# Gated decay linear attention block with a routed LoRA feed-forward layer

A Trainium2 kernel in raw Bass, and a series of changes to it. Each change is traced through the code, then its result is given.

The kernel runs eight groups of four heads; each head projects query, key and gate (values once per group), forms decayed scores per batch, applies them to the values and gates the result. Operands are split into a high and a low FP32R part: the scalar engine copies the high part (`wh`, `xh`, `sh`, `yh`), the vector engine subtracts to get the low part, and the tensor engine adds three products with `mm3`. Weight chunks arrive by DMA into five `raw` slots and are split into ten `wh`/`wl` slots, and the eight PSUM banks hold projections (0 to 3), scores and attention (4 to 7), the groups' output tiles (6 and 7) and, at the end, the tail's output and FFN tiles. After the groups a tail finishes the output projection, applies the RMS scale, the residual, a layer norm, the router with its LoRA experts, and a second layer norm. Each engine has its own instruction stream, and counted semaphores alone order them.

## The inputs

The reference program's inputs, by name, type and shape:

~~~text
L0_attn_hidden_states: float32 [4, 256, 512]
L0_attn_qkv_w: float32 [12288, 512]
L0_attn_out_w: float32 [512, 4096]
L0_attn_gate_w: float32 [4096, 512]
L0_attn_norm_w: float32 [4096]
L0_ffn_base_W: float32 [512, 512]
L0_ffn_base_b: float32 [512]
L0_ffn_router_W: float32 [15, 512]
L0_ffn_router_b: float32 [15]
L0_ffn_A: float32 [8, 16, 512]
L0_ffn_B: float32 [8, 512, 16]
L0_ffn_expert_map: int32 [15]
~~~

## The kernel

This version passes the check below.

~~~python
import numpy as np
import concourse.bass as bass
from concourse import mybir
from concourse.alu_op_type import AluOpType as ALU
from contextlib import ExitStack
FP32 = mybir.dt.float32
FP32R = mybir.dt.float32r
I32 = mybir.dt.int32
ACT = mybir.ActivationFunctionType
AX = mybir.AxisListType
P = 128
BATCH, SEQ, HID = 4, 256, 512
TOK = BATCH * SEQ
TT = TOK // P
HEADS, BLOCK = 32, 32
KT = HID // P
HG = 4
GROUPS = HEADS // HG
W = 512
SC = SEQ + P
NEXP, NROUTE, RANK = 8, 15, 16
AR = NEXP * RANK + 16
SCALING = 2.0
EPS = 1e-5
CHUNKS = (["q", "k", "v", "v", "v", "v", "g"] + ["q", "k", "o", "o", "o", "o", "g"]
          + ["q", "k", "g"] + ["q", "k", "g"])
NCH = len(CHUNKS)
QCH = [0, 7, 14, 17]
KCH = [1, 8, 15, 18]
GCH = [6, 13, 16, 19]
VCH, OCH = 2, 9
AHEAD = 10
RAW = 5
XCH = 2 * KT
TAIL_OCH, BASECH, BCH = 0, 4, 8
CONSTS = 7
NSTREAM = GROUPS * NCH + AHEAD
PROJ = ["q"] * 2 + ["k"] * 2 + ["v"] * TT + ["g"] * 2 + (["q"] * 2 + ["k"] * 2 + ["g"] * 2) * 3
NPROJ = len(PROJ)
NSILU = sum(j != "g" for j in PROJ)
NGATE = NPROJ - NSILU
QJOB, KJOB, GJOB, VJOB = [0, 14, 20, 26], [2, 16, 22, 28], [12, 18, 24, 30], 4
DVE_X = 3
TAIL_BANK = [4, 5, 2, 3, 0, 1, 6, 7]
def silu_no(i):
    return sum(j != "g" for j in PROJ[:i])
def gate_no(i):
    return sum(j == "g" for j in PROJ[:i])
def build(nc, stream, xt, x, decay, norm_w, base_b, lora_router, router_b, expert_map, ident_in, ones_in, fresh_in, out):
    ctx = ExitStack()
    with ctx:
        def sb(name, shape, dt=FP32):
            return ctx.enter_context(nc.sbuf_tensor(name, shape, dt))
        def sem(name):
            return ctx.enter_context(nc.semaphore(name))
        raw = sb("raw", [P, RAW, W])
        wh = sb("wh", [P, AHEAD, W], FP32R)
        wl = sb("wl", [P, AHEAD, W], FP32R)
        xh = sb("xh", [P, KT, TOK], FP32R)
        xl = sb("xl", [P, KT, TOK], FP32R)
        q2 = sb("q2", [P, 2, TOK], FP32R)
        qh, ql = q2[:, 0, :], q2[:, 1, :]
        kh = sb("kh", [P, TOK], FP32R)
        kl = sb("kl", [P, TOK], FP32R)
        vh = sb("vh", [P, TT, W], FP32R)
        vl = sb("vl", [P, TT, W], FP32R)
        s2 = sb("s2", [P, 2, BATCH, SC], FP32R)
        sh, sl = s2[:, 0, :, :], s2[:, 1, :, :]
        yh = sb("yh", [P, HG, TOK], FP32R)
        yl = sb("yl", [P, HG, TOK], FP32R)
        sig = sb("sig", [P, 2, W])
        gate = sb("gate", [P, 2, W])
        sfull = sb("sfull", [P, 2, W])
        sq = sb("sq", [P, 2, W])
        bb = sq[:, 0, :]
        sqacc = sb("sqacc", [P, 2, W])
        acc = sb("acc", [P, TT, HID])
        dec = sb("dec", [P, 2, SEQ])
        nw = sb("nw", [P, HEADS])
        ident = sb("ident", [P, P])
        ones = sb("ones", [P, 2])
        ar = sb("ar", [P, KT, AR])
        arh = sb("arh", [P, KT, AR], FP32R)
        arl = sb("arl", [P, KT, AR], FP32R)
        rb = sb("rb", [P, NROUTE])
        emap = sb("emap", [P, NROUTE], I32)
        fresh = sb("fresh", [P, HG * NROUTE])
        route = sb("route", [P, NEXP, NROUTE])
        rms = sb("rms", [P, TT])
        meansq = sb("meansq", [P, TT])
        warm = sb("warm", [P, TT])
        half_power = sb("half_power", [P, TT])
        stat = sb("stat", [P, 2 * TT, 6])
        mv = sb("mv", [P, 2 * TT, 2])
        var_eps = sb("var_eps", [P, 2 * TT])
        neg_mean = sb("neg_mean", [P, 2 * TT])
        rstd = sb("rstd", [P, 2 * TT])
        shift = sb("shift", [P, 2 * TT])
        prob = sb("prob", [P, HG, NROUTE])
        red = sb("red", [P, HG])
        top = sb("top", [P, HG, NEXP])
        above = sb("above", [P, HG, NROUTE])
        equal = sb("equal", [P, HG, NROUTE])
        taken = sb("taken", [P, HG, NROUTE])
        wexp = sfull[:, :, :].rearrange("p a n -> p (a n)")[:, 0:HG * NEXP * NROUTE]\
            .rearrange("p (t e i) -> p t e i", t=HG, e=NEXP)
        wsum = sb("wsum", [P, HG, NEXP])
        hw = sig[:, 0, :].rearrange("p (t n) -> p t n", t=HG)
        ps = ctx.enter_context(nc.psum_tensor("ps", [P, 8, W], FP32))
        PROJ_B, S_B, AO_B = 0, 4, 6
        x_in = [sem(f"x_in{i}") for i in range(XCH)]
        x_hi, x_lo, acc_zero = sem("x_hi"), sem("x_lo"), sem("acc_zero")
        raw_in = [sem(f"raw_in{i}") for i in range(RAW)]
        bias_in = sem("bias_in")
        dec_in = [sem(f"dec_in{i}") for i in range(2)]
        const_in = sem("const_in")
        stored = [sem(f"stored{t}") for t in range(TT)]
        split_hi, split_lo = sem("split_hi"), sem("split_lo")
        ar_hi, ar_lo = sem("ar_hi"), sem("ar_lo")
        proj_done, sig_done, silu_full = sem("proj_done"), sem("sig_done"), sem("silu_full")
        silu_hi, silu_lo, gate_done = sem("silu_hi"), sem("silu_lo"), sem("gate_done")
        s_parts = sem("s_parts")
        s_done, s_full, s_hi, s_lo = sem("s_done"), sem("s_full"), sem("s_hi"), sem("s_lo")
        att_done, sq_done, sq_added = sem("att_done"), sem("sq_done"), sem("sq_added")
        att_part, att_full = sem("att_part"), sem("att_full")
        y_full, y_hi, y_lo = sem("y_full"), sem("y_hi"), sem("y_lo")
        o_done, o_added = sem("o_done"), sem("o_added")
        ss_done, meansq_done, rms_done, power_set = sem("ss_done"), sem("meansq_done"), sem("rms_done"), sem("power_set")
        acc_scaled, x_added, dve_x_added, x1_done, stats_done = sem("acc_scaled"), sem("x_added"), sem("dve_x_added"), sem("x1_done"), sem("stats_done")
        affine_done, ln1_done, bias_added = sem("affine_done"), sem("ln1_done"), sem("bias_added")
        pool_step = sem("pool_step")
        tr_done, tr_hi, tr_lo = sem("tr_done"), sem("tr_hi"), sem("tr_lo")
        hl_done, shifted, exp_done, hw_done = sem("hl_done"), sem("shifted"), sem("exp_done"), sem("hw_done")
        ht_done, ht_hi, ht_lo = sem("ht_done"), sem("ht_hi"), sem("ht_lo")
        ffn_done, ffn_read, out_ready = sem("ffn_done"), sem("ffn_read"), sem("out_ready")
        dve_step = sem("dve_step")
        block = ctx.enter_context(nc.Block())
        def half(i):
            return slice(i * W, i * W + W)
        def tile(t):
            return slice(t * P, t * P + P)
        def att_banks(e, c0, c1):
            return ps[:, S_B + 2 * e:S_B + 2 * e + 2, c0:c1]
        def by_batch(ap):
            return ap.rearrange("p (b n) -> p b n", b=2)
        def f32(ap):
            return ap.bitcast(FP32)
        @block.sync
        def _(sp):
            def load(m):
                sp.dma_start(raw[:, m % RAW, :], stream[m]).then_inc(raw_in[m % RAW], 16)
            load(0)
            for c in range(XCH):
                sp.dma_start(acc[:, c, :], xt[c]).then_inc(x_in[c], 16)
            for m in range(1, RAW):
                load(m)
            for m in range(RAW, AHEAD):
                sp.wait_ge(split_lo, m - RAW + 1)
                load(m)
            for dst, src in ((nw[:, :], norm_w), (ident[:, :], ident_in), (ones[:, :], ones_in),
                             (rb[:, :], router_b.partition_broadcast(P)),
                             (emap[:, :], expert_map.partition_broadcast(P)), (ar[:, :, :], lora_router),
                             (fresh[:, :], fresh_in.partition_broadcast(P))):
                sp.dma_start(dst, src).then_inc(const_in, 16)
            with sp.Fori(0, GROUPS) as g:
                for j in range(NCH):
                    m0 = AHEAD + j
                    sp.wait_ge(split_lo, g * NCH + (m0 - RAW + 1))
                    src = stream[bass.ds(g * NCH + m0, 1), :, :].rearrange("a p n -> p (a n)")
                    sp.dma_start(raw[:, m0 % RAW, :], src).then_inc(raw_in[m0 % RAW], 16)
            for t in range(TT):
                m = NSTREAM + t
                if t == RAW:
                    sp.wait_ge(sq_added, 2 + 2 * HEADS)
                    sp.dma_start(bb, base_b.partition_broadcast(P)).then_inc(bias_in, 16)
                if t < RAW:
                    sp.wait_ge(split_lo, m - RAW + 1)
                else:
                    sp.wait_ge(dve_x_added, t - RAW + 1)
                sp.dma_start(raw[:, m % RAW, :], x[tile(t), :]).then_inc(raw_in[m % RAW], 16)
            for t in range(TT):
                sp.wait_ge(out_ready, t + 1)
                sp.dma_start(out[tile(t), :], acc[:, t, :]).then_inc(stored[t], 16)
            for t in range(TT):
                sp.wait_ge(stored[t], 16)
        def ffn_bank(t):
            return TAIL_BANK[t % 4 + 2]
        def hl_bank(f, b):
            return ps[:, 6 - 2 * f + b, 0:2 * AR].rearrange("p (t n) -> p t n", t=2)
        def arrived(eng, g, m0):
            eng.wait_ge(raw_in[m0 % RAW], g * (16 * NCH // RAW) + 16 * (m0 // RAW + 1))
        @block.scalar
        def _(act):
            def load_decay(h, slot):
                src = decay[bass.ds(h, 1), :, :].rearrange("a p n -> p (a n)")
                act.dma_start(dec[:, slot, :], src).then_inc(dec_in[slot], 16)
            def split_chunk(g, u):
                arrived(act, g, AHEAD + u)
                s = CHUNKS[:u].count("g")
                if CHUNKS[u] != "o":
                    jobs = {"q": QJOB[s] + 2, "k": KJOB[s] + 2, "v": VJOB + TT, "g": GJOB[s] + 2}[CHUNKS[u]]
                    act.wait_ge(proj_done, g * NPROJ + jobs)
                elif not isinstance(g, int):
                    act.wait_ge(o_done, g * TT)
                nc.scalar.activation(wh[:, u % AHEAD, :], raw[:, (AHEAD + u) % RAW, :], ACT.Copy)\
                    .then_inc(split_hi, 1)
            def front(g, i):
                n = silu_no(i)
                act.wait_ge(proj_done, g * NPROJ + (i + 1))
                if n >= 2 or not isinstance(g, int):
                    act.wait_ge(silu_lo, g * NSILU + (n - 1))
                nc.scalar.activation(sig[:, n % 2, :], ps[:, PROJ_B + i % 4, :], ACT.Sigmoid).then_inc(sig_done, 1)
            def back(g, i, dst):
                n = silu_no(i)
                act.wait_ge(silu_full, g * NSILU + (n + 1))
                nc.scalar.activation(dst, sig[:, n % 2, :], ACT.Copy).then_inc(silu_hi, 1)
            def gate_half(g, s, e):
                i = GJOB[s] + e
                act.wait_ge(proj_done, g * NPROJ + (i + 1))
                if s > 0 or not isinstance(g, int):
                    act.wait_ge(y_lo, g * (2 * HG) + (2 * (s - 1) + e + 1))
                nc.scalar.activation(gate[:, e, :], ps[:, PROJ_B + i % 4, :], ACT.Sigmoid).then_inc(gate_done, 1)
            def scores(g, s, batches):
                for b in batches:
                    act.wait_ge(s_full, g * (HG * BATCH) + (s * BATCH + b + 1))
                    nc.scalar.activation(sh[:, b, :], sfull[:, b % 2, 0:SC], ACT.Copy).then_inc(s_hi, 1)
            def attention(g, s):
                r = (s - 1) % HG
                for e in range(2):
                    act.wait_ge(att_done, g * (2 * HG) + (2 * (s - 1) + e + 1))
                    nc.scalar.activation(by_batch(sfull[:, e, 0:SEQ]), att_banks(e, SEQ, SC), ACT.Copy)\
                        .then_inc(att_part, 1)
                for e in range(2):
                    a = 2 * (s - 1) + e
                    act.wait_ge(att_full, g * (2 * HG) + (a + 1))
                    if a >= 2 or not isinstance(g, int) or g > 0:
                        act.wait_ge(sq_added, g * (2 * HG) + (a + 1))
                    nc.scalar.activation(by_batch(sq[:, e, :]), att_banks(e, 0, SEQ), ACT.Square).then_inc(sq_done, 1)
                for e in range(2):
                    act.wait_ge(y_full, g * (2 * HG) + (2 * (s - 1) + e + 1))
                    nc.scalar.activation(yh[:, r, half(e)], gate[:, e, :], ACT.Copy).then_inc(y_hi, 1)
            def group(g, first):
                for s in range(HG):
                    q, k = QJOB[s], KJOB[s]
                    front(g, q)
                    front(g, q + 1)
                    back(g, q, qh[:, half(0)])
                    front(g, k)
                    back(g, q + 1, qh[:, half(1)])
                    front(g, k + 1)
                    back(g, k, kh[:, half(0)])
                    back(g, k + 1, kh[:, half(1)])
                    if s == 0 and first:
                        for m in range(GCH[0], AHEAD):
                            split_first(m)
                    if s < 2:
                        split_chunk(g, QCH[s])
                        split_chunk(g, KCH[s])
                    if s > 0 or not first:
                        attention(g, s)
                    if s == 0:
                        for t in range(TT):
                            front(g, VJOB + t)
                            if t:
                                back(g, VJOB + t - 1, vh[:, t - 1, :])
                        back(g, VJOB + TT - 1, vh[:, TT - 1, :])
                    gate_half(g, s, 0)
                    scores(g, s, (0, 1))
                    gate_half(g, s, 1)
                    scores(g, s, (2, 3))
                    load_decay(g * HG + (s + 2), s % 2)
                    for u in [range(VCH, GCH[0]), range(OCH, GCH[1]), (QCH[2], KCH[2]), (QCH[3], KCH[3])][s]:
                        split_chunk(g, u)
                    split_chunk(g, GCH[s])
            act.wait_ge(power_set, 1)
            nc.scalar.activation(warm[:, :], half_power[:, :], ACT.Sigmoid)
            def split_first(m):
                arrived(act, 0, m)
                nc.scalar.activation(wh[:, m, :], raw[:, m % RAW, :], ACT.Copy).then_inc(split_hi, 1)
            split_first(0)
            for c in range(XCH):
                act.wait_ge(x_in[c], 16)
                nc.scalar.activation(xh[:, c % KT, half(c // KT)], acc[:, c, :], ACT.Copy).then_inc(x_hi, 1)
            load_decay(0, 0)
            load_decay(1, 1)
            for m in range(1, GCH[0]):
                split_first(m)
            group(0, True)
            with act.Fori(1, GROUPS) as g:
                group(g, False)
            attention(GROUPS, 0)
            def scale_acc(t):
                nc.scalar.activation(acc[:, t, :], acc[:, t, :], ACT.Copy, scale=rms[:, t:t + 1]).then_inc(acc_scaled, 1)
            def normalize(n, done):
                act.wait_ge(affine_done, n + 1)
                nc.scalar.activation(acc[:, n % TT, :], acc[:, n % TT, :], ACT.Identity, scale=rstd[:, n:n + 1],
                                     bias=shift[:, n:n + 1]).then_inc(done, 1)
            def transposed(t):
                act.wait_ge(tr_done, t + 1)
                nc.scalar.activation(xh[:, :, tile(t)], ps[:, 4 + t % 2, :].rearrange("p (k n) -> p k n", k=KT),
                                     ACT.Copy).then_inc(tr_hi, 1)
            def exponent(f):
                act.wait_ge(shifted, f + 1)
                nc.scalar.activation(prob[:, :, :], prob[:, :, :], ACT.Exp).then_inc(exp_done, 1)
            def lora_transposed(f):
                act.wait_ge(ht_done, f + 1)
                nc.scalar.activation(qh[:, half(f)], ps[:, 6 + f, :], ACT.Copy).then_inc(ht_hi, 1)
            nc.scalar.activation(arh[:, :, :], ar[:, :, :], ACT.Copy).then_inc(ar_hi, 1)
            act.wait_ge(rms_done, 1)
            act.wait_ge(o_added, GROUPS * TT)
            for t in range(DVE_X, TT):
                scale_acc(t)
            normalize(0, ln1_done)
            normalize(1, ln1_done)
            transposed(0)
            transposed(1)
            normalize(2, ln1_done)
            normalize(3, ln1_done)
            transposed(2)
            transposed(3)
            normalize(4, ln1_done)
            normalize(5, ln1_done)
            transposed(4)
            transposed(5)
            normalize(6, ln1_done)
            normalize(7, ln1_done)
            transposed(6)
            transposed(7)
            exponent(0)
            lora_transposed(0)
            exponent(1)
            lora_transposed(1)
            for t in range(TT):
                normalize(TT + t, out_ready)
            for i in range(2):
                act.wait_ge(dec_in[i], 16 * (HEADS // 2 + 1))
        @block.vector
        def _(dve):
            def minus(dst, full, hi):
                return nc.vector.tensor_tensor(dst, full, f32(hi), ALU.subtract)
            def split_chunk(g, u):
                dve.wait_ge(split_hi, g * NCH + (AHEAD + u + 1))
                minus(wl[:, u % AHEAD, :], raw[:, (AHEAD + u) % RAW, :], wh[:, u % AHEAD, :])\
                    .then_inc(split_lo, 1)
            def front(g, i):
                n = silu_no(i)
                dve.wait_ge(sig_done, g * NSILU + (n + 1))
                nc.vector.tensor_tensor(sig[:, n % 2, :], ps[:, PROJ_B + i % 4, :], sig[:, n % 2, :], ALU.mult)\
                    .then_inc(silu_full, 1)
            def back(g, i, hi, lo):
                n = silu_no(i)
                dve.wait_ge(silu_hi, g * NSILU + (n + 1))
                minus(lo, sig[:, n % 2, :], hi).then_inc(silu_lo, 1)
            def mask(g, s, b):
                n = s * BATCH + b
                if n >= 2 or not isinstance(g, int):
                    dve.wait_ge(s_lo, g * (HG * BATCH) + (n - 1))
                dve.wait_ge(s_done, g * (HG * BATCH) + (n + 1))
                full, part = sfull[:, b % 2, :], ps[:, S_B + b, :]
                nc.vector.tensor_tensor(full[:, SEQ:W].rearrange("p (a n) -> p a n", a=2),
                                        part[:, SEQ:W].rearrange("p (a n) -> p a n", a=2),
                                        dec[:, s % 2, 0:P].unsqueeze(1).broadcast_to([P, 2, P]), ALU.mult)
                nc.vector.tensor_tensor(full[:, 0:SEQ], part[:, 0:SEQ], dec[:, s % 2, :], ALU.mult)\
                    .then_inc(s_parts, 1)
                dve.wait_ge(s_parts, g * (HG * BATCH) + (n + 1))
                nc.vector.tensor_tensor(full[:, SEQ:SC], full[:, SEQ:SC], full[:, SC:W], ALU.add).then_inc(s_full, 1)
            def scores_lo(g, s, b):
                dve.wait_ge(s_hi, g * (HG * BATCH) + (s * BATCH + b + 1))
                minus(sl[:, b, :], sfull[:, b % 2, 0:SC], sh[:, b, :]).then_inc(s_lo, 1)
            def scores(g, s):
                dve.wait_ge(dec_in[s % 2], g * (16 * HG // 2) + 16 * (s // 2 + 1))
                if s > 0 or not isinstance(g, int):
                    dve.wait_ge(att_full, g * (2 * HG) + 2 * s)
                for b in (0, 2):
                    mask(g, s, b)
                    mask(g, s, b + 1)
                    scores_lo(g, s, b)
                    scores_lo(g, s, b + 1)
            def attention(g, s):
                r = (s - 1) % HG
                for e in range(2):
                    dve.wait_ge(att_part, g * (2 * HG) + (2 * (s - 1) + e + 1))
                    nc.vector.tensor_tensor(att_banks(e, P, SEQ), att_banks(e, P, SEQ), by_batch(sfull[:, e, 0:SEQ]),
                                            ALU.add).then_inc(att_full, 1)
                for e in range(2):
                    a = 2 * (s - 1) + e
                    dve.wait_ge(sq_done, g * (2 * HG) + (a + 1))
                    dve.wait_ge(gate_done, g * NGATE + (a + 1))
                    h = g * HG + (s - 1)
                    scale = nw[:, h:h + 1] if isinstance(h, int) else nw[:, bass.ds(h, 1)]
                    nc.vector.scalar_tensor_tensor(out=by_batch(gate[:, e, :]), in0=att_banks(e, 0, SEQ), scalar=scale,
                                                   in1=by_batch(gate[:, e, :]), op0=ALU.mult, op1=ALU.mult)\
                        .then_inc(y_full, 1)
                for e in range(2):
                    a = 2 * (s - 1) + e
                    dve.wait_ge(sq_added, g * (2 * HG) + (a + 1))
                    nc.vector.tensor_tensor(sqacc[:, e, :], sqacc[:, e, :], sq[:, e, :], ALU.add)\
                        .then_inc(sq_added, 1)
                    dve.wait_ge(y_hi, g * (2 * HG) + (a + 1))
                    minus(yl[:, r, half(e)], gate[:, e, :], yh[:, r, half(e)]).then_inc(y_lo, 1)
            def output(g, t):
                dve.wait_ge(o_done, g * TT + (t - TT + 1))
                dve.wait_ge(o_added, g * TT + (t + 1 - TT))
                nc.vector.tensor_tensor(acc[:, t, :], acc[:, t, :], ps[:, AO_B + t % 2, :], ALU.add)\
                    .then_inc(o_added, 1)
            def group(g, first):
                for s in range(HG):
                    q, k = QJOB[s], KJOB[s]
                    front(g, q)
                    front(g, q + 1)
                    back(g, q, qh[:, half(0)], ql[:, half(0)])
                    front(g, k)
                    back(g, q + 1, qh[:, half(1)], ql[:, half(1)])
                    front(g, k + 1)
                    back(g, k, kh[:, half(0)], kl[:, half(0)])
                    back(g, k + 1, kh[:, half(1)], kl[:, half(1)])
                    if s == 0 and first:
                        for m in range(GCH[0], AHEAD):
                            split_first(m)
                    if s == 1 and not first:
                        output(g, 0)
                        output(g, 1)
                    if s < 2:
                        split_chunk(g, QCH[s])
                        split_chunk(g, KCH[s])
                    if s == 1 and not first:
                        for t in range(2, TT):
                            output(g, t)
                    if s > 0 or not first:
                        attention(g, s)
                    if s == 0:
                        for t in range(TT):
                            front(g, VJOB + t)
                            if t:
                                back(g, VJOB + t - 1, vh[:, t - 1, :], vl[:, t - 1, :])
                        back(g, VJOB + TT - 1, vh[:, TT - 1, :], vl[:, TT - 1, :])
                    scores(g, s)
                    for u in [range(VCH, GCH[0]), range(OCH, GCH[1]), (QCH[2], KCH[2]), (QCH[3], KCH[3])][s]:
                        split_chunk(g, u)
                    split_chunk(g, GCH[s])
            def split_first(m):
                dve.wait_ge(split_hi, m + 1)
                minus(wl[:, m, :], raw[:, m % RAW, :], wh[:, m, :]).then_inc(split_lo, 1)
            split_first(0)
            for c in range(XCH):
                dve.wait_ge(x_hi, c + 1)
                minus(xl[:, c % KT, half(c // KT)], acc[:, c, :], xh[:, c % KT, half(c // KT)]).then_inc(x_lo, 1)
            for m in range(1, GCH[0]):
                split_first(m)
            dve.wait_ge(const_in, CONSTS * 16)
            group(0, True)
            with dve.Fori(1, GROUPS) as g:
                group(g, False)
            attention(GROUPS, 0)
            steps = [0]
            dve.wait_ge(ar_hi, 1)
            minus(arl[:, :, :], ar[:, :, :], arh[:, :, :]).then_inc(ar_lo, 1)
            def link(ins):
                steps[0] += 1
                ins.then_inc(dve_step, 1)
                dve.wait_ge(dve_step, steps[0])
            def moments(n):
                link(nc.vector.bn_stats(stat[:, n, :], acc[:, n % TT, :]))
                nc.vector.bn_aggr(mv[:, n, :], stat[:, n, :]).then_inc(stats_done, 1)
            def first_residual(t):
                dve.wait_ge(o_done, (GROUPS - 1) * TT + t + 1)
                if t < DVE_X:
                    dve.wait_ge(dve_x_added, t + 1)
                else:
                    dve.wait_ge(x_added, t + 1 - DVE_X)
                nc.vector.scalar_tensor_tensor(out=acc[:, t, :], in0=ps[:, TAIL_BANK[t], :], scalar=rms[:, t:t + 1],
                                               in1=acc[:, t, :], op0=ALU.mult, op1=ALU.add).then_inc(x1_done, 1)
                dve.wait_ge(x1_done, t + 1)
                moments(t)
            def transposed(t):
                dve.wait_ge(tr_hi, t + 1)
                minus(xl[:, :, tile(t)], ps[:, 4 + t % 2, :].rearrange("p (k n) -> p k n", k=KT),
                      xh[:, :, tile(t)]).then_inc(tr_lo, 1)
            def router(f):
                dve.wait_ge(hl_done, f + 1)
                each = [P, HG, NROUTE]
                for b in range(2):
                    lg = hl_bank(f, b)[:, :, NEXP * RANK:NEXP * RANK + NROUTE]
                    link(nc.vector.tensor_tensor(prob[:, 2 * b:2 * b + 2, :], lg,
                                                 rb[:, :].unsqueeze(1).broadcast_to([P, 2, NROUTE]), ALU.add))
                link(nc.vector.tensor_reduce(red[:, :], prob[:, :, :], AX.X, ALU.max))
                nc.vector.tensor_tensor(prob[:, :, :], prob[:, :, :], red[:, :].unsqueeze(2).broadcast_to(each),
                                        ALU.subtract).then_inc(shifted, 1)
                dve.wait_ge(exp_done, f + 1)
                link(nc.vector.tensor_reduce(red[:, :], prob[:, :, :], AX.X, ALU.add))
                link(nc.vector.reciprocal(red[:, :], red[:, :]))
                link(nc.vector.tensor_tensor(prob[:, :, :], prob[:, :, :],
                                             red[:, :].unsqueeze(2).broadcast_to(each), ALU.mult))
                for q in range(HG):
                    link(nc.vector.max(top[:, q, :], prob[:, q, :]))
                eighth = top[:, :, NEXP - 1:NEXP].broadcast_to(each)
                link(nc.vector.tensor_tensor(above[:, :, :], prob[:, :, :], eighth, ALU.is_gt))
                link(nc.vector.tensor_tensor(equal[:, :, :], prob[:, :, :], eighth, ALU.is_equal))
                link(nc.vector.tensor_reduce(red[:, :], above[:, :, :], AX.X, ALU.add))
                link(nc.vector.tensor_tensor_scan(taken[:, :, :].rearrange("p t n -> p (t n)"), fresh[:, :],
                                                  equal[:, :, :].rearrange("p t n -> p (t n)"), 0.0,
                                                  ALU.mult, ALU.add))
                link(nc.vector.tensor_tensor(taken[:, :, :], taken[:, :, :],
                                             red[:, :].unsqueeze(2).broadcast_to(each), ALU.add))
                link(nc.vector.scalar_tensor_tensor(out=equal[:, :, :], in0=taken[:, :, :], scalar=float(NEXP),
                                                    in1=equal[:, :, :], op0=ALU.is_le, op1=ALU.mult))
                link(nc.vector.tensor_tensor(above[:, :, :], above[:, :, :], equal[:, :, :], ALU.add))
                link(nc.vector.tensor_tensor(prob[:, :, :], prob[:, :, :], above[:, :, :], ALU.mult))
                link(nc.vector.tensor_tensor(wexp[:, :, :, :],
                                             prob[:, :, :].unsqueeze(2).broadcast_to([P, HG, NEXP, NROUTE]),
                                             route[:, :, :].unsqueeze(1).broadcast_to([P, HG, NEXP, NROUTE]), ALU.mult))
                link(nc.vector.tensor_reduce(wsum[:, :, :], wexp[:, :, :, :], AX.X, ALU.add))
                for b in range(2):
                    two = slice(2 * b, 2 * b + 2)
                    nc.vector.tensor_tensor(
                        hw[:, two, :].rearrange("p t (e r) -> p t e r", e=NEXP),
                        hl_bank(f, b)[:, :, 0:NEXP * RANK].rearrange("p t (e r) -> p t e r", e=NEXP),
                        wsum[:, two, :].unsqueeze(3).broadcast_to([P, 2, NEXP, RANK]), ALU.mult).then_inc(hw_done, 1)
            def lora_transposed(f):
                dve.wait_ge(ht_hi, f + 1)
                minus(ql[:, half(f)], ps[:, 6 + f, :], qh[:, half(f)]).then_inc(ht_lo, 1)
            def second_residual(t):
                dve.wait_ge(ffn_done, t + 1)
                dve.wait_ge(bias_added, t + 1)
                nc.vector.tensor_tensor(acc[:, t, :], acc[:, t, :], ps[:, ffn_bank(t), :], ALU.add).then_inc(ffn_read, 1)
            def second_moments(t):
                dve.wait_ge(ffn_read, t + 1)
                moments(TT + t)
            for e in range(NEXP):
                link(nc.vector.tensor_scalar(route[:, e, :], emap[:, :], float(e), SCALING, ALU.is_equal, ALU.mult))
            dve.wait_ge(ss_done, 1)
            nc.vector.tensor_scalar(meansq[:, :], ps[:, 7, 0:TT], 1.0 / (HEADS * P), EPS, ALU.mult, ALU.add)\
                .then_inc(meansq_done, 1)
            dve.wait_ge(rms_done, 1)
            for t in range(DVE_X):
                m = NSTREAM + t
                arrived(dve, 0, m)
                dve.wait_ge(o_added, GROUPS * TT)
                nc.vector.scalar_tensor_tensor(out=acc[:, t, :], in0=acc[:, t, :], scalar=rms[:, t:t + 1],
                                               in1=raw[:, m % RAW, :], op0=ALU.mult, op1=ALU.add).then_inc(dve_x_added, 1)
            for t in range(4):
                first_residual(t)
            transposed(0)
            transposed(1)
            first_residual(4)
            first_residual(5)
            transposed(2)
            transposed(3)
            first_residual(6)
            first_residual(7)
            for t in range(4, TT):
                transposed(t)
            router(0)
            lora_transposed(0)
            for t in range(4):
                second_residual(t)
            router(1)
            for t in range(4):
                second_moments(t)
            lora_transposed(1)
            for t in range(4, TT):
                second_residual(t)
                second_moments(t)
        @block.gpsimd
        def _(pool):
            steps = [0]
            def link(ins):
                steps[0] += 1
                ins.then_inc(pool_step, 1)
                pool.wait_ge(pool_step, steps[0])
            def affine(n):
                pool.wait_ge(stats_done, n + 1)
                nc.gpsimd.tensor_scalar(neg_mean[:, n:n + 1], mv[:, n, 0:1], -1.0, None, ALU.mult)
                link(nc.gpsimd.tensor_scalar(var_eps[:, n:n + 1], mv[:, n, 1:2], EPS, None, ALU.add))
                link(nc.gpsimd.tensor_tensor(rstd[:, n:n + 1], var_eps[:, n:n + 1], half_power[:, 0:1], ALU.pow))
                nc.gpsimd.tensor_tensor(shift[:, n:n + 1], neg_mean[:, n:n + 1], rstd[:, n:n + 1], ALU.mult)\
                    .then_inc(affine_done, 1)
            def add_x(t):
                m = NSTREAM + t
                pool.wait_ge(acc_scaled, t + 1 - DVE_X)
                arrived(pool, 0, m)
                nc.gpsimd.tensor_tensor(acc[:, t, :], acc[:, t, :], raw[:, m % RAW, :], ALU.add).then_inc(x_added, 1)
            def add_bias(t):
                pool.wait_ge(bias_in, 16)
                pool.wait_ge(tr_done, t + 1)
                nc.gpsimd.tensor_tensor(acc[:, t, :], acc[:, t, :], bb, ALU.add).then_inc(bias_added, 1)
            nc.gpsimd.memset(half_power[:, :], -0.5).then_inc(power_set, 1)
            nc.gpsimd.memset(sqacc[:, :, :], 0.0).then_inc(sq_added, 2)
            pool.wait_ge(x_lo, XCH)
            nc.gpsimd.memset(acc[:, :, :], 0.0).then_inc(o_added, TT)
            pool.wait_ge(power_set, 1)
            pool.wait_ge(const_in, CONSTS * 16)
            pool.wait_ge(meansq_done, 1)
            nc.gpsimd.tensor_tensor(rms[:, :], meansq[:, :], half_power[:, :], ALU.pow).then_inc(rms_done, 1)
            add_x(3)
            add_x(4)
            for t in range(TT):
                affine(t)
                if t + 5 < TT:
                    add_x(t + 5)
            for t in range(TT):
                add_bias(t)
            for t in range(TT):
                affine(TT + t)
        @block.tensor
        def _(pe):
            def mm3(dst, wt, mv_, start, stop):
                nc.tensor.matmul(dst, wt[0], mv_[0], start=start, stop=False)
                nc.tensor.matmul(dst, wt[0], mv_[1], start=False, stop=False)
                return nc.tensor.matmul(dst, wt[1], mv_[0], start=False, stop=stop)
            def chunk_ready(g, n):
                pe.wait_ge(split_lo, g * NCH + (n + 1))
            def bank_free(g, i):
                j, back = (i - 4, 0) if i >= 4 else (i - 4 + NPROJ, 1)
                if back and isinstance(g, int):
                    return
                if PROJ[j] == "g":
                    pe.wait_ge(gate_done, g * NGATE + (gate_no(j) + 1 - back * NGATE))
                else:
                    pe.wait_ge(silu_full, g * NSILU + (silu_no(j) + 1 - back * NSILU))
            def project(g, i, c, e, ready=None):
                bank_free(g, i)
                r = c % AHEAD
                for k in range(KT):
                    if ready is not None:
                        ready(k)
                    last = mm3(ps[:, PROJ_B + i % 4, :], (wh[:, r, tile(k)], wl[:, r, tile(k)]),
                               (xh[:, k, half(e)], xl[:, k, half(e)]), k == 0, k == KT - 1)
                last.then_inc(proj_done, 1)
            def both_halves(g, i, c):
                chunk_ready(g, c)
                project(g, i, c, 0)
                project(g, i + 1, c, 1)
            def values(g):
                for k in range(KT):
                    chunk_ready(g, VCH + k)
                for t in range(TT):
                    i = VJOB + t
                    bank_free(g, i)
                    for k in range(KT):
                        r = (VCH + k) % AHEAD
                        last = mm3(ps[:, PROJ_B + i % 4, :], (xh[:, k, tile(t)], xl[:, k, tile(t)]),
                                   (wh[:, r, :], wl[:, r, :]), k == 0, k == KT - 1)
                    last.then_inc(proj_done, 1)
            def scores(g, s, batches):
                pe.wait_ge(silu_lo, g * NSILU + (silu_no(KJOB[s] + 1) + 1))
                for b in batches:
                    if b % 2 == 0 and (s > 0 or not isinstance(g, int)):
                        pe.wait_ge(y_full, g * (2 * HG) + (2 * (s - 1) + b // 2 + 1))
                    q0 = b * SEQ
                    mm3(ps[:, S_B + b, 0:SEQ], (kh[:, q0:q0 + P], kl[:, q0:q0 + P]),
                        (qh[:, q0:q0 + SEQ], ql[:, q0:q0 + SEQ]), True, True)
                    nc.tensor.matmul(ps[:, S_B + b, SEQ:W], kh[:, q0 + P:q0 + SEQ], q2[:, :, q0 + P:q0 + SEQ],
                                     start=True, stop=False)
                    nc.tensor.matmul(ps[:, S_B + b, SEQ:SC], kl[:, q0 + P:q0 + SEQ], qh[:, q0 + P:q0 + SEQ],
                                     start=False, stop=True).then_inc(s_done, 1)
            def attention(g, s):
                r = (s - 1) % HG
                hs = slice(r * P, r * P + P)
                if s == 1:
                    pe.wait_ge(silu_lo, g * NSILU + (silu_no(VJOB + TT - 1) + 1))
                pe.wait_ge(s_lo, g * (HG * BATCH) + s * BATCH)
                for e in range(2):
                    if e and s == 1 and not isinstance(g, int):
                        pe.wait_ge(o_added, g * TT + TT)
                    for b in (2 * e, 2 * e + 1):
                        bank = ps[:, S_B + b, :]
                        mm3(bank[:, 0:SEQ], (vh[:, 2 * b, hs], vl[:, 2 * b, hs]),
                            (sh[:, b, 0:SEQ], sl[:, b, 0:SEQ]), True, False)
                        nc.tensor.matmul(bank[:, P:SC], vh[:, 2 * b + 1, hs], s2[:, :, b, SEQ:SC],
                                         start=False, stop=False, skip_group_check=True)
                        last = nc.tensor.matmul(bank[:, P:SEQ], vl[:, 2 * b + 1, hs], sh[:, b, SEQ:SC],
                                                start=False, stop=True)
                    last.then_inc(att_done, 1)
            def output(g, t):
                if t < 2:
                    pe.wait_ge(y_lo, g * (2 * HG))
                else:
                    pe.wait_ge(o_added, g * TT + (t - 1))
                for hh in range(HG):
                    r = (OCH + hh) % AHEAD
                    last = mm3(ps[:, AO_B + t % 2, :], (yh[:, hh, tile(t)], yl[:, hh, tile(t)]),
                               (wh[:, r, :], wl[:, r, :]), hh == 0, hh == HG - 1)
                last.then_inc(o_done, 1)
            def group(g, first):
                for s in range(HG):
                    if s == 0 and first:
                        chunk_ready(g, 0)
                        project(g, 0, 0, 0, ready=lambda k: pe.wait_ge(x_lo, k + 1))
                        project(g, 1, 0, 1, ready=lambda k: pe.wait_ge(x_lo, KT + k + 1))
                    else:
                        both_halves(g, QJOB[s], QCH[s])
                    both_halves(g, KJOB[s], KCH[s])
                    if s == 1 and not first:
                        chunk_ready(g, OCH + HG - 1)
                        pe.wait_ge(s_full, g * (HG * BATCH) + BATCH)
                        for t in range(TT):
                            output(g, t)
                    if s > 0 or not first:
                        attention(g, s)
                    if s == 0:
                        values(g)
                    chunk_ready(g, GCH[s])
                    project(g, GJOB[s], GCH[s], 0)
                    scores(g, s, (0, 1))
                    project(g, GJOB[s] + 1, GCH[s], 1)
                    scores(g, s, (2, 3))
            group(0, True)
            with pe.Fori(1, GROUPS) as g:
                group(g, False)
            def tail_output(t, heads):
                for hh in heads:
                    last = mm3(ps[:, TAIL_BANK[t], :], (yh[:, hh, tile(t)], yl[:, hh, tile(t)]),
                               (wh[:, TAIL_OCH + hh, :], wl[:, TAIL_OCH + hh, :]), hh == 0, hh == HG - 1)
                return last
            def sum_of_squares():
                pe.wait_ge(sq_added, 2 + 2 * HEADS)
                pe.wait_ge(y_full, 2 * HEADS)
                for t in range(TT):
                    last = nc.tensor.matmul(ps[:, 7, t:t + 1], sqacc[:, t // 4, tile(t % 4)], ones[:, 0:1],
                                            start=True, stop=True)
                last.then_inc(ss_done, 1)
            def transposed(t):
                pe.wait_ge(ln1_done, t + 1)
                if t >= 2:
                    pe.wait_ge(tr_lo, t - 1)
                for k in range(KT):
                    last = nc.tensor.transpose(ps[:, 4 + t % 2, tile(k)], acc[:, t, tile(k)], ident[:, :])
                last.then_inc(tr_done, 1)
            def router_and_lora(f):
                if f:
                    pe.wait_ge(tr_lo, TT)
                else:
                    pe.wait_ge(x1_done, TT)
                for q in range(4):
                    t = 4 * f + q
                    pe.wait_ge(tr_lo, t + 1)
                    for k in range(KT):
                        last = mm3(hl_bank(f, q // 2)[:, q % 2, :], (xh[:, k, tile(t)], xl[:, k, tile(t)]),
                                   (arh[:, k, :], arl[:, k, :]), k == 0, k == KT - 1)
                last.then_inc(hl_done, 1)
            def base(t):
                pe.wait_ge(tr_lo, t + 1)
                if t < 4:
                    pe.wait_ge(x1_done, t + 3)
                else:
                    pe.wait_ge(ffn_read, t - 3)
                for k in range(KT):
                    mm3(ps[:, ffn_bank(t), :], (xh[:, k, tile(t)], xl[:, k, tile(t)]),
                        (wh[:, BASECH + k, :], wl[:, BASECH + k, :]), k == 0, False)
            def lora(t):
                mm3(ps[:, ffn_bank(t), :], (qh[:, tile(t)], ql[:, tile(t)]), (wh[:, BCH, :], wl[:, BCH, :]),
                    False, True).then_inc(ffn_done, 1)
            def lora_transposed(f):
                pe.wait_ge(hw_done, 2 * f + 2)
                for q in range(4):
                    last = nc.tensor.transpose(ps[:, 6 + f, tile(q)], hw[:, q, :], ident[:, :])
                last.then_inc(ht_done, 1)
            pe.wait_ge(y_lo, 2 * (HEADS - 1))
            chunk_ready(GROUPS, TAIL_OCH + HG - 1)
            pe.wait_ge(silu_full, GROUPS * NSILU)
            first_heads = range(HG - 1)
            tail_output(4, first_heads)
            tail_output(5, first_heads)
            pe.wait_ge(gate_done, GROUPS * NGATE)
            tail_output(2, first_heads)
            tail_output(3, first_heads)
            attention(GROUPS, 0)
            pe.wait_ge(y_full, 2 * HEADS - 1)
            tail_output(0, first_heads)
            sum_of_squares()
            tail_output(1, first_heads)
            pe.wait_ge(y_lo, 2 * HEADS)
            for t in range(6):
                tail_output(t, [HG - 1]).then_inc(o_done, 1)
            pe.wait_ge(meansq_done, 1)
            tail_output(6, range(HG)).then_inc(o_done, 1)
            transposed(0)
            transposed(1)
            tail_output(7, range(HG)).then_inc(o_done, 1)
            pe.wait_ge(ar_lo, 1)
            chunk_ready(GROUPS, BCH)
            base(0)
            transposed(2)
            transposed(3)
            base(1)
            transposed(4)
            transposed(5)
            base(2)
            transposed(6)
            transposed(7)
            router_and_lora(0)
            base(3)
            router_and_lora(1)
            lora_transposed(0)
            pe.wait_ge(ht_lo, 1)
            for t in range(4):
                lora(t)
            for t in (4, 5, 6):
                base(t)
            lora_transposed(1)
            pe.wait_ge(ht_lo, 2)
            lora(4)
            lora(5)
            lora(6)
            base(7)
            lora(7)
def decay_tables():
    f = np.float32
    base = f(1.0 / 2.0 ** (8.0 / HEADS))
    factor = f(1.0 - 1 / (32 - 1 + 1e-05) + 1e-05)
    slope = (base ** (np.arange(HEADS, dtype=f) + f(1)) * factor).astype(np.float64)
    d = np.arange(SEQ)[None, :] - np.arange(P)[:, None]
    table = np.where(d >= 0, np.exp(-slope[:, None, None] * np.maximum(d, 0)), 0.0).astype(f)
    return np.concatenate([table, table[:2]], axis=0)
def kernel(L0_attn_hidden_states, L0_attn_qkv_w, L0_attn_out_w, L0_attn_gate_w, L0_attn_norm_w, L0_ffn_base_W,
           L0_ffn_base_b, L0_ffn_router_W, L0_ffn_router_b, L0_ffn_A, L0_ffn_B, L0_ffn_expert_map):
    from concourse import bacc
    from concourse.bass_utils import run_bass_kernel_spmd
    x = np.ascontiguousarray(L0_attn_hidden_states).reshape(TOK, HID)
    qkv = np.asarray(L0_attn_qkv_w).reshape(HEADS, 3, P, KT, P)
    gate = np.asarray(L0_attn_gate_w).reshape(HEADS, P, KT, P)
    def per_head(w):
        return w.transpose(0, 3, 2, 1).reshape(HEADS, P, W)
    wq, wk, wg = per_head(qkv[:, 0]), per_head(qkv[:, 1]), per_head(gate)
    wv = qkv[:, 2].reshape(GROUPS, HG, P, KT, P).transpose(0, 3, 4, 1, 2).reshape(GROUPS, KT, P, W)
    wo = np.asarray(L0_attn_out_w).reshape(HID, HEADS, P).transpose(1, 2, 0)
    xt = x.reshape(2, W, KT, P).transpose(0, 2, 3, 1).reshape(XCH, P, W)
    chunks = []
    for g in range(GROUPS):
        place = {"q": 0, "k": 0, "g": 0, "v": 0, "o": 0}
        for kind in CHUNKS:
            n = place[kind]
            place[kind] += 1
            if kind == "v":
                chunks.append(wv[g, n])
            elif kind == "o":
                chunks.append(wo[HG * (g - 1) + n] if g else np.zeros_like(wo[0]))
            else:
                chunks.append({"q": wq, "k": wk, "g": wg}[kind][HG * g + n])
    chunks += list(wo[HEADS - HG:])
    chunks += list(np.asarray(L0_ffn_base_W).reshape(HID, KT, P).transpose(1, 2, 0))
    chunks.append(np.asarray(L0_ffn_B).transpose(0, 2, 1).reshape(NEXP * RANK, HID))
    chunks.append(np.zeros_like(wo[0]))
    lora_router = np.zeros((P, KT, AR), np.float32)
    lora_router[:, :, :NEXP * RANK] = np.asarray(L0_ffn_A).reshape(NEXP * RANK, KT, P).transpose(2, 1, 0)
    lora_router[:, :, NEXP * RANK:NEXP * RANK + NROUTE] = \
        np.asarray(L0_ffn_router_W).reshape(NROUTE, KT, P).transpose(2, 1, 0)
    fresh = np.ones((HG, NROUTE), np.float32)
    fresh[:, 0] = 0.0
    arrays = {
        "stream": np.stack(chunks), "xt": xt, "x": x, "decay": decay_tables(),
        "norm_w": np.asarray(L0_attn_norm_w).reshape(HEADS, P).T,
        "base_b": np.asarray(L0_ffn_base_b), "lora_router": lora_router, "router_b": np.asarray(L0_ffn_router_b),
        "expert_map": np.asarray(L0_ffn_expert_map),
        "ident_in": np.eye(P, dtype=np.float32), "ones_in": np.ones((P, 2), np.float32), "fresh_in": fresh.reshape(-1),
    }
    arrays = {n: np.ascontiguousarray(a) for n, a in arrays.items()}
    nc = bacc.Bacc("TRN2", target_bir_lowering=False, num_devices=1, dynamic_dma_scratch_size=1024)
    args = {n: nc.dram_tensor(n, a.shape, mybir.dt.from_np(a.dtype), kind="ExternalInput").ap()
            for n, a in arrays.items()}
    out = nc.dram_tensor("out", (TOK, HID), FP32, kind="ExternalOutput").ap()
    build(nc, out=out, **args)
    r = run_bass_kernel_spmd(nc, [arrays], core_ids=[0])
    return r.results[0]["out"].reshape(L0_attn_hidden_states.shape)
~~~

## The check

Each version is built for the chip and then run in the instruction-level simulator with its race detector on. The run must end, and the outputs must be finite and agree with the reference within bounds. A version can fail by a data race (a PSUM bank conflict among them), a semaphore race, a deadlock, NaN or inf, wrong values, a read of memory that it has not written, or a refusal by the build. The simulator fills memory that was never written with NaN and refuses most reads of bytes that still belong to an earlier tile.

## Change 1, to the kernel above

~~~diff
--- before.py
+++ after.py
@@ -41,7 +41,7 @@
 NGATE = NPROJ - NSILU
 QJOB, KJOB, GJOB, VJOB = [0, 14, 20, 26], [2, 16, 22, 28], [12, 18, 24, 30], 4
 DVE_X = 3
-TAIL_BANK = [4, 5, 2, 3, 0, 1, 6, 7]
+TAIL_BANK = [4, 5, 0, 1, 2, 3, 6, 7]
 def silu_no(i):
     return sum(j != "g" for j in PROJ[:i])
 def gate_no(i):
@@ -183,8 +183,6 @@
                 sp.dma_start(out[tile(t), :], acc[:, t, :]).then_inc(stored[t], 16)
             for t in range(TT):
                 sp.wait_ge(stored[t], 16)
-        def ffn_bank(t):
-            return TAIL_BANK[t % 4 + 2]
         def hl_bank(f, b):
             return ps[:, 6 - 2 * f + b, 0:2 * AR].rearrange("p (t n) -> p t n", t=2)
         def arrived(eng, g, m0):
@@ -265,9 +263,8 @@
                                 back(g, VJOB + t - 1, vh[:, t - 1, :])
                         back(g, VJOB + TT - 1, vh[:, TT - 1, :])
                     gate_half(g, s, 0)
-                    scores(g, s, (0, 1))
                     gate_half(g, s, 1)
-                    scores(g, s, (2, 3))
+                    scores(g, s, range(BATCH))
                     load_decay(g * HG + (s + 2), s % 2)
                     for u in [range(VCH, GCH[0]), range(OCH, GCH[1]), (QCH[2], KCH[2]), (QCH[3], KCH[3])][s]:
                         split_chunk(g, u)
@@ -522,7 +519,7 @@
             def second_residual(t):
                 dve.wait_ge(ffn_done, t + 1)
                 dve.wait_ge(bias_added, t + 1)
-                nc.vector.tensor_tensor(acc[:, t, :], acc[:, t, :], ps[:, ffn_bank(t), :], ALU.add).then_inc(ffn_read, 1)
+                nc.vector.tensor_tensor(acc[:, t, :], acc[:, t, :], ps[:, t % 4, :], ALU.add).then_inc(ffn_read, 1)
             def second_moments(t):
                 dve.wait_ge(ffn_read, t + 1)
                 moments(TT + t)
@@ -702,9 +699,8 @@
                         values(g)
                     chunk_ready(g, GCH[s])
                     project(g, GJOB[s], GCH[s], 0)
-                    scores(g, s, (0, 1))
                     project(g, GJOB[s] + 1, GCH[s], 1)
-                    scores(g, s, (2, 3))
+                    scores(g, s, range(BATCH))
             group(0, True)
             with pe.Fori(1, GROUPS) as g:
                 group(g, False)
@@ -746,10 +742,10 @@
                 else:
                     pe.wait_ge(ffn_read, t - 3)
                 for k in range(KT):
-                    mm3(ps[:, ffn_bank(t), :], (xh[:, k, tile(t)], xl[:, k, tile(t)]),
+                    mm3(ps[:, t % 4, :], (xh[:, k, tile(t)], xl[:, k, tile(t)]),
                         (wh[:, BASECH + k, :], wl[:, BASECH + k, :]), k == 0, False)
             def lora(t):
-                mm3(ps[:, ffn_bank(t), :], (qh[:, tile(t)], ql[:, tile(t)]), (wh[:, BCH, :], wl[:, BCH, :]),
+                mm3(ps[:, t % 4, :], (qh[:, tile(t)], ql[:, tile(t)]), (wh[:, BCH, :], wl[:, BCH, :]),
                     False, True).then_inc(ffn_done, 1)
             def lora_transposed(f):
                 pe.wait_ge(hw_done, 2 * f + 2)
@@ -758,17 +754,15 @@
                 last.then_inc(ht_done, 1)
             pe.wait_ge(y_lo, 2 * (HEADS - 1))
             chunk_ready(GROUPS, TAIL_OCH + HG - 1)
-            pe.wait_ge(silu_full, GROUPS * NSILU)
+            pe.wait_ge(gate_done, GROUPS * NGATE)
             first_heads = range(HG - 1)
-            tail_output(4, first_heads)
-            tail_output(5, first_heads)
-            pe.wait_ge(gate_done, GROUPS * NGATE)
             tail_output(2, first_heads)
             tail_output(3, first_heads)
             attention(GROUPS, 0)
-            pe.wait_ge(y_full, 2 * HEADS - 1)
+            tail_output(4, first_heads)
+            tail_output(5, first_heads)
+            sum_of_squares()
             tail_output(0, first_heads)
-            sum_of_squares()
             tail_output(1, first_heads)
             pe.wait_ge(y_lo, 2 * HEADS)
             for t in range(6):
~~~

The change gives the output tiles and the FFN tiles new PSUM banks, puts the four `scores` batches after both gate halves on the scalar and tensor engines, and reorders the tail. Two things are to be checked: whether `base(t)`'s wait on `x1_done` covers the last read of bank `t % 4`, and whether every reader of banks 0 to 5 is finished before the reordered `tail_output` calls write them.

`first_residual(t)` reads `ps[:, TAIL_BANK[t], :]`, increments `x1_done` and then waits for it at `t + 1`, so a count of n means that tiles 0 to n-1 have been read. With `[4, 5, 0, 1, 2, 3, 6, 7]`, banks 0 to 3 hold tiles 2 to 5, read at counts 3, 4, 5 and 6. `base(t)` for `t < 4` writes bank t after `pe.wait_ge(x1_done, t + 3)`, which asks for those same four counts. For `t >= 4` it waits for `ffn_read` at `t - 3`, raised by `second_residual(t - 4)` on that bank.

The last projections are jobs 28 to 31, in banks 0 to 3. The last `scores` waited for `silu_lo` at 7 * 24 + 24 = 192, behind the `silu_full` reads of jobs 28 and 29. Jobs 30 and 31 are read by `gate_half`, and `gate_done` at 64 counts all gates. Banks 4 and 5 hold half 0 of the last attention; `sum_of_squares()` waits for `y_full` at 64, each step of which waited for `sq_done`, before `tail_output(0, first_heads)`. Every tile meets a bank already read. The gate projections wait in `bank_free` for `silu_full`, and `gate_half` waits for the preceding head's `y_lo`; neither needs this head's scores, so moving `scores` behind them on both engines closes no circle.

Verdict: it passes the check.

Result: the version passed the check.

## Change 2, on top of change 1

~~~diff
--- before.py
+++ after.py
@@ -41,7 +41,7 @@
 NGATE = NPROJ - NSILU
 QJOB, KJOB, GJOB, VJOB = [0, 14, 20, 26], [2, 16, 22, 28], [12, 18, 24, 30], 4
 DVE_X = 3
-TAIL_BANK = [4, 5, 0, 1, 2, 3, 6, 7]
+TAIL_BANK = [4, 5, 2, 3, 0, 1, 6, 7]
 def silu_no(i):
     return sum(j != "g" for j in PROJ[:i])
 def gate_no(i):
@@ -754,15 +754,17 @@
                 last.then_inc(ht_done, 1)
             pe.wait_ge(y_lo, 2 * (HEADS - 1))
             chunk_ready(GROUPS, TAIL_OCH + HG - 1)
+            pe.wait_ge(silu_full, GROUPS * NSILU)
+            first_heads = range(HG - 1)
+            tail_output(4, first_heads)
+            tail_output(5, first_heads)
             pe.wait_ge(gate_done, GROUPS * NGATE)
-            first_heads = range(HG - 1)
             tail_output(2, first_heads)
             tail_output(3, first_heads)
             attention(GROUPS, 0)
-            tail_output(4, first_heads)
-            tail_output(5, first_heads)
+            pe.wait_ge(y_full, 2 * HEADS - 1)
+            tail_output(0, first_heads)
             sum_of_squares()
-            tail_output(0, first_heads)
             tail_output(1, first_heads)
             pe.wait_ge(y_lo, 2 * HEADS)
             for t in range(6):
~~~

The change sets `TAIL_BANK` to `[4, 5, 2, 3, 0, 1, 6, 7]` and reorders the tail's `tail_output` calls and their waits, while the FFN tiles stay in bank `t % 4`. Two things are to be checked: whether banks 0 and 1 have been read for the last time when `silu_full` admits `tail_output(4)` and `tail_output(5)`, and whether `base(t)`'s `x1_done` wait covers the `first_residual` that reads bank `t % 4`.

The last projections into banks 0 and 1 are jobs 28 and 29 of the eighth group. The scalar engine's sigmoid reads each bank before `sig_done`, and the vector engine's `front` then reads it and raises `silu_full`. `pe.wait_ge(silu_full, GROUPS * NSILU)` asks for 8 * 24 = 192, every such step, so `tail_output(4, first_heads)` and `tail_output(5, first_heads)` find both banks read.

`TAIL_BANK[4]` is 0, so `first_residual(4)` reads bank 0 and takes `x1_done` from 4 to 5. `base(0)` also writes bank 0, through `ps[:, t % 4, :]`, after `tr_lo` at 1 and `pe.wait_ge(x1_done, t + 3)`, which is 3. The vector engine issues `first_residual(0)` to `first_residual(3)`, `transposed(0)`, `transposed(1)` and only then `first_residual(4)`. Once `transposed(0)` is done the counts are 1 and 4, and `base(0)` is admitted while bank 0 holds the unread output tile 4.

No semaphore orders these matmuls against that read. `base(1)` has the same fault on bank 1 against `first_residual(5)`, but both stand later on their engines.

Verdict: it fails with a data race.

Result: the version failed with a data race.

~~~text
PsumBankConflict: PSUM bank conflict (core 0): DVE READ(ps) and the earlier PE WRITE(ps) both use PSUM bank 0, partitions 0-31, and nothing orders them: the earlier instruction is PE instruction #5146 and engine DVE is only synchronized with PE instructions through #5124. Two engines may not access one 2048-byte PSUM bank within the same 32-partition quadrant at the same time, reads included and whether or not their bytes overlap (here partitions 0-127 on PE and 0-127 on DVE): the bank is one single-ported RAM per partition and the hardware does not arbitrate. On trn2 the NEFF runs to completion and NRT reports TRAINIUM_NC_ERROR_TYPE_PSUM_COLLISION (NRT_EXEC_COMPLETED_WITH_ERR, code 1004), a colliding read can return corrupted data and a colliding Activation or DVE write is mostly dropped; measured for every pairing of a PE write, an Activation read or write and a DVE read or write in one block, clean across quadrants and across banks. Order the two with a semaphore wait, or put them on different banks. (neuron-cc's scheduler fences such pairs, in a pass concourse does not run; Tile serializes the accesses to each PSUM bank.)
[cut]
~~~

## Change 3, on top of change 1

~~~diff
--- before.py
+++ after.py
@@ -385,8 +385,8 @@
                     dve.wait_ge(gate_done, g * NGATE + (a + 1))
                     h = g * HG + (s - 1)
                     scale = nw[:, h:h + 1] if isinstance(h, int) else nw[:, bass.ds(h, 1)]
-                    nc.vector.scalar_tensor_tensor(out=by_batch(gate[:, e, :]), in0=att_banks(e, 0, SEQ), scalar=scale,
-                                                   in1=by_batch(gate[:, e, :]), op0=ALU.mult, op1=ALU.mult)\
+                    nc.vector.scalar_tensor_tensor(out=gate[:, e, :], in0=ps[:, AO_B + e, :], scalar=scale,
+                                                   in1=gate[:, e, :], op0=ALU.mult, op1=ALU.mult)\
                         .then_inc(y_full, 1)
                 for e in range(2):
                     a = 2 * (s - 1) + e
@@ -411,17 +411,10 @@
                     front(g, k + 1)
                     back(g, k, kh[:, half(0)], kl[:, half(0)])
                     back(g, k + 1, kh[:, half(1)], kl[:, half(1)])
-                    if s == 0 and first:
-                        for m in range(GCH[0], AHEAD):
-                            split_first(m)
+                    split_chunk(g, QCH[s])
+                    split_chunk(g, KCH[s])
                     if s == 1 and not first:
-                        output(g, 0)
-                        output(g, 1)
-                    if s < 2:
-                        split_chunk(g, QCH[s])
-                        split_chunk(g, KCH[s])
-                    if s == 1 and not first:
-                        for t in range(2, TT):
+                        for t in range(TT):
                             output(g, t)
                     if s > 0 or not first:
                         attention(g, s)
@@ -432,7 +425,7 @@
                                 back(g, VJOB + t - 1, vh[:, t - 1, :], vl[:, t - 1, :])
                         back(g, VJOB + TT - 1, vh[:, TT - 1, :], vl[:, TT - 1, :])
                     scores(g, s)
-                    for u in [range(VCH, GCH[0]), range(OCH, GCH[1]), (QCH[2], KCH[2]), (QCH[3], KCH[3])][s]:
+                    for u in {0: range(VCH, VCH + KT), 1: range(OCH, OCH + HG)}.get(s, ()):
                         split_chunk(g, u)
                     split_chunk(g, GCH[s])
             def split_first(m):
~~~

The change makes the vector engine's gating step read `ps[:, AO_B + e, :]` instead of `att_banks(e, 0, SEQ)`, and rearranges that engine's `split_first`, `split_chunk` and `output` calls. Two things are to be checked: whether the bank at `AO_B + e` holds the attention result of half `e`, and whether the vector engine still splits every chunk, in an order that agrees with `split_hi`, `split_lo` and the scalar engine.

The tensor engine's `attention` writes half e into banks `S_B + b` for `b in (2 * e, 2 * e + 1)`: banks 4 and 5 for half 0, 6 and 7 for half 1, with the result in columns 0 to 255. `ps[:, AO_B + e, :]` is the whole of bank 6 or 7, so half 0 would gate batch 2 and leftover columns. That is a fault, but gating first runs in `attention(g, 1)` of group 0, after the tensor engine has projected the gate of head 0.

Before its group the vector engine splits chunks 0 to 5, which fills `wl` slots 0 to 5 and brings `split_lo` to 6. Its next split is `split_chunk(g, QCH[s])` with u = 0: the scalar engine supplies `split_hi` 11, slot 0 is rewritten, and `split_lo` becomes 7.

`chunk_ready(g, GCH[s])` asks for 6 + 1 = 7 and passes, and `project(g, GJOB[s], GCH[s], 0)` reads `wl` slot 6. The first write of slot 6 is `split_chunk(g, GCH[s])`, behind masks that wait for `s_done`, which the tensor engine raises after this projection. The slot is read unwritten.

Verdict: it reads memory that it has not written, or goes out of bounds.

Result: the version read memory that it had not written, or went out of bounds.

~~~text
RuntimeError: Attempt to read data for sbuf tensor wl (id: 8) accessed memory that's uninitialized
~~~

## Change 4, on top of change 1

~~~diff
--- before.py
+++ after.py
@@ -442,7 +442,7 @@
             for c in range(XCH):
                 dve.wait_ge(x_hi, c + 1)
                 minus(xl[:, c % KT, half(c // KT)], acc[:, c, :], xh[:, c % KT, half(c // KT)]).then_inc(x_lo, 1)
-            for m in range(1, GCH[0]):
+            for m in range(1, AHEAD):
                 split_first(m)
             dve.wait_ge(const_in, CONSTS * 16)
             group(0, True)
@@ -545,9 +545,11 @@
             transposed(3)
             first_residual(6)
             first_residual(7)
-            for t in range(4, TT):
-                transposed(t)
+            transposed(4)
+            transposed(5)
             router(0)
+            transposed(6)
+            transposed(7)
             lora_transposed(0)
             for t in range(4):
                 second_residual(t)
@@ -642,15 +644,15 @@
             def scores(g, s, batches):
                 pe.wait_ge(silu_lo, g * NSILU + (silu_no(KJOB[s] + 1) + 1))
                 for b in batches:
-                    if b % 2 == 0 and (s > 0 or not isinstance(g, int)):
-                        pe.wait_ge(y_full, g * (2 * HG) + (2 * (s - 1) + b // 2 + 1))
+                    n = s * BATCH + b
+                    if n >= 2 or not isinstance(g, int):
+                        pe.wait_ge(s_full, g * (HG * BATCH) + (n - 1))
                     q0 = b * SEQ
-                    mm3(ps[:, S_B + b, 0:SEQ], (kh[:, q0:q0 + P], kl[:, q0:q0 + P]),
+                    mm3(ps[:, S_B + b % 2, 0:SEQ], (kh[:, q0:q0 + P], kl[:, q0:q0 + P]),
                         (qh[:, q0:q0 + SEQ], ql[:, q0:q0 + SEQ]), True, True)
-                    nc.tensor.matmul(ps[:, S_B + b, SEQ:W], kh[:, q0 + P:q0 + SEQ], q2[:, :, q0 + P:q0 + SEQ],
-                                     start=True, stop=False)
-                    nc.tensor.matmul(ps[:, S_B + b, SEQ:SC], kl[:, q0 + P:q0 + SEQ], qh[:, q0 + P:q0 + SEQ],
-                                     start=False, stop=True).then_inc(s_done, 1)
+                    mm3(ps[:, S_B + b % 2, SEQ:SC], (kh[:, q0 + P:q0 + SEQ], kl[:, q0 + P:q0 + SEQ]),
+                        (qh[:, q0 + P:q0 + SEQ], ql[:, q0 + P:q0 + SEQ]), True, True)\
+                        .then_inc(s_done, 1)
             def attention(g, s):
                 r = (s - 1) % HG
                 hs = slice(r * P, r * P + P)
~~~

The change has the vector engine split all first `AHEAD` chunks before `group(0, True)`, runs `router(0)` before the last two `transposed` calls, and writes `scores` into two alternating banks. Two things are to be checked: whether `mask` reads the bank and columns that `scores` wrote for each batch, and whether `split_hi` can reach `AHEAD` before the vector engine has entered its group.

`scores` on the tensor engine now writes batch b to bank `S_B + b % 2`, and its second block only to columns `SEQ:SC`, 256 to 383. `mask` still takes `ps[:, S_B + b, :]` and reads columns `SEQ:W`, 256 to 511. Batches 2 and 3 are therefore looked for in banks 6 and 7, and columns 384 to 511 are not supplied. This is a fault, but `mask` lies inside the vector engine's group, which has to be entered first.

Before its group the scalar engine runs `split_first(0)` and `for m in range(1, GCH[0])`, six increments of `split_hi`. The vector engine goes on to `split_first(6)` and waits for 7.

The seventh increment is the scalar engine's own `split_first(6)`, inside `group(0, True)` after `back(g, k + 1, kh[:, half(1)])`. Earlier there, `back(g, q, qh[:, half(0)])` waits for `silu_full` at 1. Only the vector engine's `front` raises `silu_full`, and it stands behind the wait for 7. The tensor engine fills jobs 0 to 3 and stops in `bank_free` for job 4, also at `silu_full` 1. The circle is closed.

Verdict: it deadlocks.

Result: the version deadlocked.

~~~text
DeadlockException: Deadlock detected!
simulate(): machine quiescent with 46 timeline(s) still parked — deadlock:
  core 0 I-1233: parked on SemWait { wait: SyncWait { sync_type: semaphore, id: 128, ant_name: Some("split_hi"), wait_mode: sem_ge_imm, wait_value: Some(7), wait_reg: None }, receive_overhead_ns: 7 }
  core 0 I-1235: parked on DeviceAcquire { device: Engine { engine: DVE, component: WAIT_STAGE }, role: OTHER, parts: DeviceParts { mask: 65535, mode: 0 } }
  core 0 I-1237: parked on DeviceAcquire { device: Engine { engine: DVE, component: WAIT_STAGE }, role: OTHER, parts: DeviceParts { mask: 65535, mode: 0 } }
  core 0 I-1239: parked on DeviceAcquire { device: Engine { engine: DVE, component: WAIT_STAGE }, role: OTHER, parts: DeviceParts { mask: 65535, mode: 0 } }
[cut]
~~~

## Change 5, to the kernel above

~~~diff
--- before.py
+++ after.py
@@ -250,12 +250,8 @@
                     front(g, k + 1)
                     back(g, k, kh[:, half(0)])
                     back(g, k + 1, kh[:, half(1)])
-                    if s == 0 and first:
-                        for m in range(GCH[0], AHEAD):
-                            split_first(m)
-                    if s < 2:
-                        split_chunk(g, QCH[s])
-                        split_chunk(g, KCH[s])
+                    split_chunk(g, QCH[s])
+                    split_chunk(g, KCH[s])
                     if s > 0 or not first:
                         attention(g, s)
                     if s == 0:
@@ -269,7 +265,7 @@
                     gate_half(g, s, 1)
                     scores(g, s, (2, 3))
                     load_decay(g * HG + (s + 2), s % 2)
-                    for u in [range(VCH, GCH[0]), range(OCH, GCH[1]), (QCH[2], KCH[2]), (QCH[3], KCH[3])][s]:
+                    for u in {0: range(VCH, VCH + KT), 1: range(OCH, OCH + HG)}.get(s, ()):
                         split_chunk(g, u)
                     split_chunk(g, GCH[s])
             act.wait_ge(power_set, 1)
@@ -283,7 +279,7 @@
                 nc.scalar.activation(xh[:, c % KT, half(c // KT)], acc[:, c, :], ACT.Copy).then_inc(x_hi, 1)
             load_decay(0, 0)
             load_decay(1, 1)
-            for m in range(1, GCH[0]):
+            for m in range(1, AHEAD):
                 split_first(m)
             group(0, True)
             with act.Fori(1, GROUPS) as g:
~~~

The change has the scalar engine split all first `AHEAD` chunks before its group, and in every head split the query and key chunks before `attention`; the vector engine is unchanged. Two things are to be checked: whether each `raw` chunk can arrive, given the `split_lo` increments made by then, without a circular wait, and whether each `wh` slot has lost all its readers when the earlier `split_chunk` overwrites it.

`load(m)` for m of 5 to 9 waits for `split_lo` at m - 4, at most 5. The vector engine splits chunks 0 to 5 before its group, each needing only the scalar engine's copy of that chunk, so `split_lo` reaches 6 and chunk 9 arrives. Inside a group, `split_chunk(g, u)` needs a load that waits for g * 20 + u + 6. The moved u = 14 and 15 need 20 and 21 above g * 20, and the vector engine has made 24 by the end of head 1. For u = 17 and 18 the needs are 23 and 24, against 27 after head 2. Those splits wait on no scalar step of the following head, so no circle forms.

Chunk u = 14 goes to `wh` slot 4, whose previous readers are the vector subtraction and jobs 20 and 21. Those jobs passed `chunk_ready`, so the subtraction is over, and `split_chunk` waits for `proj_done` at g * 32 + 22. For u = 15, 17 and 18 the counts are 24, 28 and 30, again past both halves. A `raw` slot is reloaded only after its `split_lo`, so the later vector split finds its chunk.

Verdict: it passes the check.

Result: the version passed the check.
